# A change to a kernel

A Trainium2 kernel in Tile for eight cores. Each change is traced through the code before it is run; then its result is given, and at the end why.

## The inputs

From the reference program:

~~~python
kernel_name = 'mk_seq_preln_d1_jaxref_r4_102af7'
~~~

The reference program's inputs, by name, type and shape, before any split over the cores:

~~~text
L0_attn_x: bfloat16 [8, 512, 256]
L0_attn_qkv_w: bfloat16 [768, 256]
L0_attn_out_w: bfloat16 [256, 256]
L0_ffn_w1_w: bfloat16 [1024, 256]
L0_ffn_w1_s: bfloat16 [1024]
L0_ffn_w2_w: bfloat16 [1024, 256]
L0_ffn_w2_s: bfloat16 [1024]
L0_ffn_h1_w: bfloat16 [1024, 1024]
L0_ffn_h1_s: bfloat16 [1024]
L0_ffn_h2_w: bfloat16 [1024, 1024]
L0_ffn_h2_s: bfloat16 [1024]
L0_ffn_w3_w: bfloat16 [256, 1024]
L0_ffn_w3_s: bfloat16 [256]
~~~

## The kernel

This version passes the check below.

~~~python
import numpy as np
import concourse.bass as bass
import concourse.tile as tile
from concourse import mybir
from concourse.libnrt import PhysicalAddress, get_dma_mask_from_physical, logical_to_physical_core_id
BF = mybir.dt.bfloat16
F32 = mybir.dt.float32
I32 = mybir.dt.int32
E = mybir.EngineType
ACT = mybir.ActivationFunctionType
ALU = mybir.AluOpType
ALL = ("core_a", "core_b", "hbm")
def input_shard_spec():
    return {
        "L0_attn_x": (ALL, None, None),
        "L0_ffn_w1_w": (ALL, None),
        "L0_ffn_w1_s": (ALL,),
        "L0_ffn_w2_w": (ALL, None),
        "L0_ffn_w2_s": (ALL,),
        "L0_ffn_h1_w": (ALL, None),
        "L0_ffn_h1_s": (ALL,),
        "L0_ffn_h2_w": (ALL, None),
        "L0_ffn_h2_s": (ALL,),
        "L0_ffn_w3_w": (None, ALL),
    }
def _constants():
    import ml_dtypes
    ident = np.eye(128, dtype=np.float32)
    perm = np.zeros((128, 256), np.float32)
    for h in range(8):
        for d in range(16):
            perm[16 * h + d, 32 * h + d] = 1.0
        for i in range(8):
            perm[16 * h + 2 * i + 1, 32 * h + 16 + 2 * i] = -1.0
            perm[16 * h + 2 * i, 32 * h + 16 + 2 * i + 1] = 1.0
    p = np.arange(128)
    jm = ((p[:, None] // 32 == p[None, :] // 32) & (p[:, None] % 16 == p[None, :] % 16)).astype(np.float32)
    diag = (p[:, None] <= p[None, :]).astype(np.float32)
    prev = (p[:, None] >= p[None, :]).astype(np.float32)
    prev0 = np.maximum(prev, (p[:, None] < 4).astype(np.float32))
    inv = (1.0 / np.float32(10000.0) ** (np.arange(0, 16, 2, dtype=np.float32) / np.float32(16))).astype(np.float32)
    ang = (np.arange(512, dtype=np.float32)[None, :] * inv[p % 8][:, None]).astype(np.float32)
    trig = np.where((p % 32 < 16)[:, None], np.cos(ang), np.sin(ang)).astype(np.float32)
    t, h = np.arange(4), np.arange(16)
    km = (4 * t[None, :, None] + p[:, None, None] // 32 == h[None, None, :]).astype(np.float32)
    km = np.repeat(km[..., None], 4, 3).reshape(128, 256)
    vm = np.repeat((p[:, None] // 4 == h[None, :]).astype(np.float32)[..., None], 17, 2).reshape(128, 272)
    sel = (p[:, None] == (np.arange(64) % 4)[None, :]).astype(np.float32)
    first = np.concatenate([ident, perm * 0.25, perm], 1)
    ones = np.ones((128, 128), np.float32)
    second = np.concatenate([trig, jm, diag, prev0, diag, prev, diag, prev, diag, km, vm, sel, ones], 1)
    return first.astype(ml_dtypes.bfloat16), second.astype(ml_dtypes.bfloat16)
def kernel(tc, ins, outs):
    nc = tc.nc
    out = outs[0]
    x = ins["L0_attn_x"]
    c1, c2 = _constants()
    c1_d = nc.inline_tensor(c1, name="const_first")
    c2_d = nc.inline_tensor(c2, name="const_second")
    groups = [list(range(8))]
    from contextlib import ExitStack
    with ExitStack() as es:
        sb = es.enter_context(tc.sbuf_pool(name="sb", bufs=1))
        wk = es.enter_context(tc.sbuf_pool(name="wk", bufs=2))
        pS = es.enter_context(tc.psum_pool(name="pS", bufs=2))
        pO = es.enter_context(tc.psum_pool(name="pO", bufs=2))
        pG = es.enter_context(tc.psum_pool(name="pG", bufs=2))
        def big(name):
            return pS.tile([128, 2, 512], F32, name=name, tag="s")
        def one(name, shape=(128, 512), dt=F32):
            return pG.tile(list(shape), dt, name=name, tag="g")
        def acc(name, shape=(128, 512), dt=F32):
            return pO.tile(list(shape), dt, name=name, tag="o")
        k1 = sb.tile([128, 640], BF, name="k1")
        xt = sb.tile([128, 4, 256], BF, name="xt")
        wq = sb.tile([128, 6, 256], BF, name="wq")
        k2 = sb.tile([128, 640], BF, name="k2")
        k3 = sb.tile([128, c2.shape[1] - 640], BF, name="k3")
        w12 = sb.tile([128, 2, 256], BF, name="w12")
        h1n = sb.tile([128, 1024], BF, name="h1n")
        h2n = sb.tile([128, 1024], BF, name="h2n")
        w3n = sb.tile([128, 2, 128], BF, name="w3n")
        scl = sb.tile([128, 4], BF, name="scl")
        scl3 = sb.tile([128, 2], BF, name="scl3")
        wo = sb.tile([128, 2, 256], BF, name="wo")
        xr = x[0].rearrange("(t p) e -> p t e", p=128)
        wqr = ins["L0_attn_qkv_w"].rearrange("(t p) e -> p t e", p=128)
        nc.sync.dma_start(out=xt[:, 0:2, :], in_=xr[:, 0:2, :])
        nc.scalar.dma_start(out=k1[:], in_=c1_d[:, :])
        nc.sync.dma_start(out=wq[:, 2:4, :], in_=wqr[:, 2:4, :])
        nc.scalar.dma_start(out=wq[:, 0:2, :], in_=wqr[:, 0:2, :])
        nc.sync.dma_start(out=k2[:], in_=c2_d[:, 0:640])
        nc.sync.dma_start(out=xt[:, 2:4, :], in_=xr[:, 2:4, :])
        nc.sync.dma_start(out=wq[:, 4:6, :], in_=wqr[:, 4:6, :])
        for i, n in enumerate(["w1_s", "w2_s", "h1_s", "h2_s"]):
            nc.sync.dma_start(out=scl[:, i : i + 1], in_=ins["L0_ffn_" + n].rearrange("(p o) -> p o", o=1))
        nc.sync.dma_start(out=w12[:, 0, :], in_=ins["L0_ffn_w1_w"][:, :])
        nc.sync.dma_start(out=w12[:, 1, :], in_=ins["L0_ffn_w2_w"][:, :])
        nc.sync.dma_start(out=k3[:], in_=c2_d[:, 640:])
        nc.sync.dma_start(out=h1n[:], in_=ins["L0_ffn_h1_w"][:, :])
        nc.sync.dma_start(out=scl3[:], in_=ins["L0_ffn_w3_s"].rearrange("(t p) -> p t", p=128))
        nc.sync.dma_start(out=h2n[:], in_=ins["L0_ffn_h2_w"][:, :])
        nc.sync.dma_start(out=w3n[:], in_=ins["L0_ffn_w3_w"].rearrange("(t p) e -> p t e", p=128))
        nc.sync.dma_start(out=wo[:], in_=ins["L0_attn_out_w"].rearrange("(t p) e -> p t e", p=128))
        ident = k1[:, 0:128]
        perms = [k1[:, 128:384], k1[:, 384:640]]
        trig = k2[:, 0:512]
        jm = k2[:, 512:640]
        maskA = k3[:, 0:384]
        maskB = k3[:, 384:896]
        kmask = k3[:, 896:1152].rearrange("p (t h g) -> p t h g", t=4, h=16)
        vmask = k3[0:64, 1152:1424]
        sel = k3[:, 1424:1488]
        ones = k3[:, 1488:1616]
        halfc = sb.tile([128, 4], F32, name="halfc")
        nc.gpsimd.memset(halfc[:], -0.5)
        zeros = sb.tile([128, 512], BF, name="zeros")
        nc.vector.memset(zeros[:], 0.0)
        wqT = [sb.tile([128, 2, 512], BF, name=f"wqT{i}") for i in range(2)]
        wvT = sb.tile([128, 2, 256], BF, name="wvT")
        woT = sb.tile([128, 2, 256], BF, name="woT")
        xn = sb.tile([128, 4, 256], BF, name="xn")
        xnT = [sb.tile([128, 2, 256], BF, name=f"xnT{i}") for i in range(2)]
        qT = sb.tile([128, 4, 512], BF, name="qT")
        kR = sb.tile([128, 4, 512], BF, name="kR")
        kT = sb.tile([128, 4, 512], BF, name="kT")
        v1 = sb.tile([128, 4, 16, 17], BF, name="v1")
        kg = sb.tile([128, 4, 16, 4], BF, name="kg")
        vg = sb.tile([64, 272], BF, name="vg")
        pgs = sb.tile([64, 256], BF, name="pgs")
        on = sb.tile([128, 4, 256], BF, name="on")
        rc = sb.tile([128, 4, 16], F32, name="rc")
        x2 = sb.tile([128, 4, 256], F32, name="x2")
        xn2 = sb.tile([128, 4, 256], BF, name="xn2")
        xn2T = sb.tile([128, 2, 512], BF, name="xn2T")
        hA = sb.tile([128, 8, 512], BF, name="hA")
        hB = sb.tile([128, 8, 512], BF, name="hB")
        hC = sb.tile([128, 8, 512], BF, name="hC")
        ob = sb.tile([128, 4, 256], BF, name="ob")
        send1 = sb.tile([128, 4, 128], BF, name="send1")
        send2 = sb.tile([128, 8, 128], BF, name="send2")
        send3 = sb.tile([128, 10, 128], BF, name="send3")
        every1 = sb.tile([128, 8, 4, 128], BF, name="every1")
        every2 = sb.tile([128, 8, 8, 128], BF, name="every2")
        every3 = sb.tile([128, 8, 10, 128], BF, name="every3")
        sclf = sb.tile([128, 4], F32, name="sclf")
        sclf3 = sb.tile([128, 2], F32, name="sclf3")
        def stats(src, n, tag):
            st = wk.tile([128, n, 6], F32, name="st", tag="st" + tag)
            mv = wk.tile([128, n, 2], F32, name="mv", tag="mv" + tag)
            rs = wk.tile([128, n], F32, name="rs", tag="rs" + tag)
            for i in range(n):
                nc.vector.bn_stats(out=st[:, i, :], in_=src(i))
            for i in range(n):
                nc.vector.bn_aggr(out=mv[:, i, :], in_=st[:, i, :])
            nc.vector.tensor_scalar(out=rs[:], in0=mv[:, :, 1], scalar1=1e-5, scalar2=None, op0=ALU.add)
            nc.gpsimd.tensor_tensor(out=rs[:], in0=rs[:], in1=halfc[:, 0:n], op=ALU.pow)
            return mv, rs
        def normalize(src, dst, mv, rs, n, eng=None):
            for i in range(n):
                (eng or nc.vector).tensor_scalar(
                    out=dst(i), in0=src(i), scalar1=mv[:, i, 0:1], scalar2=rs[:, i : i + 1],
                    op0=ALU.subtract, op1=ALU.mult,
                )
        def transposes(ps, blocks):
            for i, b in enumerate(blocks):
                nc.tensor.transpose(ps[:, i, :], b, ident)
        def qk_weights(qk):
            if qk:
                both = big("pw")
                ps = [both[:, 0, :], both[:, 1, :]]
            else:
                ps = [acc("pw0")[:], acc("pw1")[:]]
            for kt in range(2):
                for fb in range(2):
                    nc.tensor.matmul(
                        ps[kt][:, fb * 256 : fb * 256 + 256], lhsT=wq[:, 2 * qk + fb, kt * 128 : kt * 128 + 128],
                        rhs=perms[qk], start=True, stop=True,
                    )
            return ps
        def v_weights():
            ps = one("pwv", (128, 4, 128), BF)
            transposes(ps, [wq[:, 4 + fb, kt * 128 : kt * 128 + 128] for kt in range(2) for fb in range(2)])
            nc.scalar.copy(out=wvT[:].rearrange("p k (f c) -> p (k f) c", c=128), in_=ps[:])
        def x_transpose(hf):
            t0 = 2 * hf
            ps = one("pxT", (128, 4, 128), BF)
            transposes(ps, [xn[:, t0 + t, k * 128 : k * 128 + 128] for k in range(2) for t in range(2)])
            nc.vector.tensor_copy(out=xnT[hf][:], in_=ps[:].rearrange("p (k t) c -> p k (t c)", k=2))
        def rope(hf, qk, tp, ps):
            tok = slice(256 * hf, 256 * hf + 256)
            dst = kR if qk else qT
            for j in range(2):
                for kt in range(2):
                    c = (2 * tp + j) * 128
                    nc.tensor.matmul(ps[:, j, :], lhsT=wqT[qk][:, kt, c : c + 128], rhs=xnT[hf][:, kt, :],
                                     start=kt == 0, stop=kt == 1)
            nc.vector.tensor_tensor(out=dst[:, 2 * tp : 2 * tp + 2, tok], in0=ps,
                                    in1=trig[:, tok].unsqueeze(1).to_broadcast([128, 2, 256]), op=ALU.mult)
        def pair_sum(hf, tp):
            tok = slice(256 * hf, 256 * hf + 256)
            ps = one("pk", (128, 2, 256))
            for j in range(2):
                nc.tensor.matmul(ps[:, j, :], lhsT=jm, rhs=kR[:, 2 * tp + j, tok], start=True, stop=True)
            nc.scalar.copy(out=kT[:, 2 * tp : 2 * tp + 2, tok], in_=ps[:])
        def values(hf):
            t0 = 2 * hf
            ps = one("pv", (128, 2, 256))
            for t in range(2):
                for kt in range(2):
                    nc.tensor.matmul(ps[:, t, :], lhsT=xnT[hf][:, kt, t * 128 : t * 128 + 128], rhs=wvT[:, kt, :],
                                     start=kt == 0, stop=kt == 1)
            nc.scalar.copy(out=v1[:, t0 : t0 + 2, :, 0:16], in_=ps[:].rearrange("p t (h d) -> p t h d", d=16))
        def shard_blocks(blocks, dst, eng):
            ps = one("pwt", (128, len(blocks), 128), BF)
            transposes(ps, blocks)
            if eng is nc.scalar:
                nc.scalar.copy(out=dst, in_=ps[:])
            else:
                eng.tensor_copy(out=dst, in_=ps[:])
        def scale(dst, s, eng):
            eng.tensor_scalar(out=dst, in0=dst, scalar1=s, scalar2=None, op0=ALU.mult)
        def warm(dst):
            nc.tensor.matmul(dst, lhsT=zeros[:, 0:128], rhs=zeros[:], start=True, stop=True)
        S, P, O = {}, {}, {}
        def scores(i):
            hf, pi = divmod(i, 8)
            hq, pr = divmod(pi, 2)
            ps = S[i] = big("sc")
            if i < 3 or i >= 10:
                warm(ps[:, 0, :])
            for a in range(2):
                r = 2 * pr + a
                kap = kT[32 * r : 32 * r + 32, hq, :]
                qap = qT[32 * r : 32 * r + 32, hq, :]
                s = ps[:, a, :]
                if hf == 0:
                    nc.tensor.matmul(s[:, 0:256], lhsT=kap[:, 0:128], rhs=qap[:, 0:256], start=True, stop=True)
                    nc.tensor.matmul(s[:, 256:384], lhsT=kap[:, 128:256], rhs=qap[:, 128:256], start=True, stop=True)
                else:
                    nc.tensor.matmul(s[:, 0:128], lhsT=kap[:, 128:256], rhs=qap[:, 256:384], start=True, stop=True)
                    nc.tensor.matmul(s[:, 128:384], lhsT=kap[:, 256:384], rhs=qap[:, 256:512], start=True, stop=True)
                    nc.tensor.matmul(s[:, 384:512], lhsT=kap[:, 384:512], rhs=qap[:, 384:512], start=True, stop=True)
        def exps(i):
            n = 384 if i < 8 else 512
            P[i] = wk.tile([128, 2, 512], BF, name="pT", tag="pT", bufs=6)
            nc.scalar.activation(out=P[i][:, :, 0:n], in_=S[i][:, :, 0:n], func=ACT.Exp)
        def mask(i, eng):
            n = 384 if i < 8 else 512
            m = maskA if i < 8 else maskB
            eng.tensor_tensor(out=P[i][:, :, 0:n], in0=P[i][:, :, 0:n],
                              in1=m.unsqueeze(1).to_broadcast([128, 2, n]), op=ALU.mult)
        def weighted(i):
            hf, pi = divmod(i, 8)
            if pi == 0:
                O[hf] = [acc(f"o{t}", (128, 16, 17)) for t in range(2)]
                if hf == 1:
                    for t in range(2):
                        nc.tensor.matmul(O[1][t][:].rearrange("p h d -> p (h d)"), lhsT=pgs[:, 128 * t : 128 * t + 128],
                                         rhs=vg[:], start=True, stop=False, skip_group_check=True)
            if hf == 0:
                uses = [(0, 0, 0, True, True), (1, 0, 1, True, False), (1, 1, 2, False, True)]
            else:
                uses = [(0, 1, 0, False, False), (0, 2, 1, False, True), (1, 2, 2, False, False), (1, 3, 3, False, True)]
            for a in range(2):
                h = 2 * pi + a
                for t, kc, blk, st, sp in uses:
                    nc.tensor.matmul(O[hf][t][:, h, :], lhsT=P[i][:, a, blk * 128 : blk * 128 + 128], rhs=v1[:, kc, h, :],
                                     start=st, stop=sp, skip_group_check=True)
        def globals_kv():
            nc.vector.tensor_tensor(out=kg[:], in0=kT[:, :, 0:4].unsqueeze(2).to_broadcast([128, 4, 16, 4]), in1=kmask, op=ALU.mult)
            ps = one("pvg", (64, 272))
            nc.tensor.matmul(ps[:], lhsT=sel, rhs=v1[:, 0, :, :].rearrange("p h d -> p (h d)"), start=True, stop=True)
            nc.vector.tensor_tensor(out=vg[:], in0=ps[:], in1=vmask, op=ALU.mult)
        def globals_p():
            ps = one("pg", (64, 256))
            for t in range(4):
                nc.tensor.matmul(ps[:], lhsT=kg[:, t, :, :].rearrange("p h g -> p (h g)"), rhs=qT[:, t, 256:512], start=t == 0, stop=t == 3)
            nc.scalar.activation(out=pgs[:], in_=ps[:], func=ACT.Exp)
        def divide(hf):
            for t in range(2):
                g = 2 * hf + t
                nc.vector.reciprocal(out=rc[:, g, :], in_=O[hf][t][:, :, 16])
                nc.vector.tensor_tensor(
                    out=on[:, g, :].rearrange("p (h d) -> p h d", d=16), in0=O[hf][t][:, :, 0:16],
                    in1=rc[:, g, :].unsqueeze(2).to_broadcast([128, 16, 16]), op=ALU.mult)
        oT = [sb.tile([128, 2, 2, 128], BF, name=f"oT{i}") for i in range(2)]
        LN2 = {}
        def post_a(hf):
            ps = one("poT", (128, 4, 128), BF)
            transposes(ps, [on[:, 2 * hf + t, k * 128 : k * 128 + 128] for t in range(2) for k in range(2)])
            nc.vector.tensor_copy(out=oT[hf][:].rearrange("p t k c -> p (t k) c"), in_=ps[:])
        def post_b(hf):
            t0 = 2 * hf
            ps = one("py", (128, 2, 256))
            for t in range(2):
                for k in range(2):
                    nc.tensor.matmul(ps[:, t, :], lhsT=oT[hf][:, t, k, :], rhs=woT[:, k, :], start=k == 0, stop=k == 1)
            nc.vector.tensor_tensor(out=x2[:, t0 : t0 + 2, :], in0=ps[:], in1=xt[:, t0 : t0 + 2, :], op=ALU.add)
        def post_s(hf):
            LN2[hf] = stats(lambda i: x2[:, 2 * hf + i, :], 2, "p")
        def post_c(hf):
            t0 = 2 * hf
            normalize(lambda i: x2[:, t0 + i, :], lambda i: xn2[:, t0 + i, :], *LN2[hf], 2)
        def post_d(hf):
            t0 = 2 * hf
            ps = one("px2", (128, 4, 128), BF)
            transposes(ps, [xn2[:, t0 + t, k * 128 : k * 128 + 128] for k in range(2) for t in range(2)])
            nc.scalar.copy(out=xn2T[:, :, 256 * hf : 256 * hf + 256], in_=ps[:].rearrange("p (k t) c -> p k (t c)", k=2))
        ZG = {}
        def gate_mm(hf, mp, alloc):
            tok = slice(256 * hf, 256 * hf + 256)
            z, g = ZG[hf, mp] = alloc()
            for dst, which in ((z, 0), (g, 1)):
                for j in range(2):
                    for kt in range(2):
                        nc.tensor.matmul(dst[:, j, :], lhsT=every1[:, 2 * mp + j, 2 * which + kt, :], rhs=xn2T[:, kt, tok],
                                         start=kt == 0, stop=kt == 1)
        UG = {}
        def gate_t(hf, mp, copy_g):
            z, g = ZG[hf, mp]
            th = wk.tile([128, 2, 256], BF, name="th", bufs=3)
            if copy_g:
                gs = wk.tile([128, 2, 256], BF, name="gs", bufs=4)
                nc.scalar.copy(out=gs[:], in_=g)
                g = gs[:]
            nc.scalar.activation(out=th[:], in_=z, func=ACT.Tanh, scale=0.5)
            UG[hf, mp] = z, g, th, copy_g
        def gate_u(hf, mp):
            z, g, th, copy_g = UG[hf, mp]
            u = wk.tile([128, 2, 256], BF if copy_g else F32, name="u", tag="ub" if copy_g else "u", bufs=3)
            nc.vector.scalar_tensor_tensor(out=u[:], in0=th[:], scalar=1.0, in1=z, op0=ALU.add, op1=ALU.mult)
            UG[hf, mp] = u, g
        def gate_h(hf, mp, eng):
            tok = slice(256 * hf, 256 * hf + 256)
            u, g = UG[hf, mp]
            eng.tensor_tensor(out=hA[:, 2 * mp : 2 * mp + 2, tok], in0=u[:], in1=g, op=ALU.mult)
        def gate(hf, mp):
            gate_t(hf, mp, False)
            gate_u(hf, mp)
            gate_h(hf, mp, nc.vector)
        def small_zg():
            return [one(n, (128, 2, 256))[:] for n in ("z", "gg")]
        def o_zg():
            return [acc(n, (128, 2, 256))[:] for n in ("zo", "go")]
        def big_zg():
            t = big("zg")
            return [t[:, i, :].rearrange("p (a b) -> p a b", a=2) for i in range(2)]
        def layer(ev, src, dst, tok, mps=range(4)):
            n = tok.stop - tok.start
            for mp in mps:
                ps = big("ph")
                for j in range(2):
                    for kt in range(8):
                        nc.tensor.matmul(ps[:, j, 0:n], lhsT=ev[:, 2 * mp + j, kt, :], rhs=src[:, kt, tok], start=kt == 0, stop=kt == 7)
                nc.scalar.activation(out=dst[:, 2 * mp : 2 * mp + 2, tok], in_=ps[:, :, 0:n], func=ACT.Gelu)
        def last_mm(t, ps, kts):
            for kt in kts:
                nc.tensor.matmul(ps[:], lhsT=hC[:, kt, 128 * t : 128 * t + 128],
                                 rhs=every3[:, kt, 8:10, :].rearrange("p a b -> p (a b)"), start=kt == 0, stop=kt == 7)
        def last_add(t, ps):
            nc.vector.tensor_tensor(out=ob[:, t, :], in0=ps[:], in1=x2[:, t, :], op=ALU.add)
        def h1_part(ps, mp, q):
            for j in range(2):
                for kt in (2 * q, 2 * q + 1):
                    nc.tensor.matmul(ps[:, mp % 2, 256 * j : 256 * j + 256], lhsT=every2[:, 2 * mp + j, kt, :], rhs=hA[:, kt, 0:256],
                                     start=kt == 0, stop=kt == 7, skip_group_check=True)
        def check_sums():
            le = wk.tile([128, 64], F32, name="le")
            ok = wk.tile([128, 64], BF, name="ok")
            r = rc[:].rearrange("p t h -> p (t h)")
            nc.vector.tensor_scalar(out=le[:], in0=r, scalar1=1e24, scalar2=None, op0=ALU.is_le)
            nc.vector.scalar_tensor_tensor(out=ok[:], in0=r, scalar=1e-24, in1=le[:], op0=ALU.is_ge, op1=ALU.mult)
            return ok
        def count_sums(ok):
            cnt = sb.tile([128, 1], I32, name="cnt")
            ps = one("pc", (128, 64))
            nc.tensor.matmul(ps[:], lhsT=ones, rhs=ok[:], start=True, stop=True)
            with nc.allow_low_precision("counts up to 8192"):
                nc.vector.tensor_reduce(out=cnt[:], in_=ps[:], op=ALU.add, axis=mybir.AxisListType.X)
            return cnt
        def gelu_table():
            one_ = wk.tile([128, 1], BF, name="gt")
            nc.scalar.activation(out=one_[:], in_=halfc[:, 0:1], func=ACT.Gelu)
        def redo():
            bias = wk.tile([128, 4, 512], BF, name="bias", bufs=1)
            pick = wk.tile([128, 4], BF, name="pick", bufs=1)
            nc.gpsimd.memset(bias[:], 0.0)
            for t in range(4):
                nc.gpsimd.affine_select(out=bias[:, t, :], in_=bias[:, t, :], compare_op=ALU.is_ge, fill=-1e30,
                                        base=128 * t, channel_multiplier=1, pattern=[[-1, 512]])
                if t:
                    nc.gpsimd.affine_select(out=bias[:, t, 4:512], in_=bias[:, t, 4:512], compare_op=ALU.is_ge, fill=-1e30,
                                            base=4 - 128 * t + 128, channel_multiplier=-1, pattern=[[1, 508]])
            nc.vector.memset(pick[:], 0.0)
            for r in range(4):
                nc.vector.memset(pick[32 * r : 32 * r + 32, r : r + 1], 1.0)
            kS = wk.tile([128, 512], BF, name="kS", bufs=1)
            qS = wk.tile([128, 512], BF, name="qS", bufs=1)
            vS = wk.tile([128, 4, 17], BF, name="vS", bufs=1)
            pr = wk.tile([128, 1], F32, name="pr", bufs=1)
            qt = wk.tile([128, 128], BF, name="qt", bufs=1)
            sm = wk.tile([128, 512], F32, name="sm", bufs=1)
            mx = wk.tile([128, 1], F32, name="mx", bufs=1)
            pb = wk.tile([128, 512], BF, name="pb", bufs=1)
            pq = wk.tile([128, 4, 128], BF, name="pq", bufs=1)
            iv = wk.tile([128, 1], F32, name="iv", bufs=1)
            with tc.For_i(0, 4, 1) as i:
                nc.vector.tensor_copy(out=kS[:].unsqueeze(1), in_=kT[:, bass.ds(i, 1), :])
                with tc.For_i(0, 4, 1) as r:
                    nc.vector.tensor_copy(out=pr[:], in_=pick[:, bass.ds(r, 1)])
                    nc.vector.tensor_scalar(out=qS[:].unsqueeze(1), in0=qT[:, bass.ds(i, 1), :], scalar1=pr[:], scalar2=None, op0=ALU.mult)
                    nc.vector.tensor_copy(out=vS[:], in_=v1[:].rearrange("p t h d -> p t (h d)")[:, :, bass.ds(i * 68 + r * 17, 17)])
                    with tc.For_i(0, 4, 1) as t:
                        nc.vector.tensor_copy(out=qt[:], in_=qS[:, bass.ds(t * 128, 128)])
                        sp = acc("sq")
                        nc.tensor.matmul(sp[:], lhsT=qt[:], rhs=kS[:], start=True, stop=True)
                        nc.vector.tensor_tensor(out=sm[:].unsqueeze(1), in0=sp[:].unsqueeze(1), in1=bias[:, bass.ds(t, 1), :], op=ALU.add)
                        nc.vector.tensor_reduce(out=mx[:], in_=sm[:], op=ALU.max, axis=mybir.AxisListType.X, negate=True)
                        nc.scalar.activation(out=pb[:], in_=sm[:], func=ACT.Exp, bias=mx[:], scale=1.0)
                        tp = one("pbT", (128, 4, 128), BF)
                        transposes(tp, [pb[:, 128 * c : 128 * c + 128] for c in range(4)])
                        nc.vector.tensor_copy(out=pq[:], in_=tp[:])
                        op = acc("op", (128, 17))
                        for c in range(4):
                            nc.tensor.matmul(op[:], lhsT=pq[:, c, :], rhs=vS[:, c, :], start=c == 0, stop=c == 3)
                        nc.vector.reciprocal(out=iv[:], in_=op[:, 16:17])
                        nc.vector.tensor_scalar(out=on[:].rearrange("p t e -> p (t e)")[:, bass.ds(t * 256 + i * 64 + r * 16, 16)],
                                                in0=op[:, 0:16], scalar1=iv[:], scalar2=None, op0=ALU.mult)
            tm = wk.tile([128, 256], BF, name="tm", bufs=1)
            tT = wk.tile([128, 2, 128], BF, name="tT", bufs=1)
            xf = wk.tile([128, 256], F32, name="xf", bufs=1)
            with tc.For_i(0, 4, 1) as t:
                nc.vector.tensor_copy(out=tm[:].unsqueeze(1), in_=on[:, bass.ds(t, 1), :])
                ps = one("poT", (128, 2, 128), BF)
                transposes(ps, [tm[:, 128 * k : 128 * k + 128] for k in range(2)])
                nc.vector.tensor_copy(out=tT[:], in_=ps[:])
                py = acc("py", (128, 256))
                for k in range(2):
                    nc.tensor.matmul(py[:], lhsT=tT[:, k, :], rhs=woT[:, k, :], start=k == 0, stop=k == 1)
                nc.vector.tensor_tensor(out=xf[:].unsqueeze(1), in0=py[:].unsqueeze(1), in1=xt[:, bass.ds(t, 1), :], op=ALU.add)
                nc.vector.tensor_copy(out=x2[:, bass.ds(t, 1), :], in_=xf[:].unsqueeze(1))
                mv, rs = stats(lambda i: xf[:], 1, "r")
                normalize(lambda i: xf[:], lambda i: tm[:], mv, rs, 1)
                ps = one("px2", (128, 2, 128), BF)
                transposes(ps, [tm[:, 128 * k : 128 * k + 128] for k in range(2)])
                nc.vector.tensor_copy(out=xn2T[:, :, bass.ds(t * 128, 128)], in_=ps[:])
            w1S = wk.tile([128, 4, 128], BF, name="w1S", bufs=1)
            th = wk.tile([128, 256], F32, name="thr", bufs=1)
            with tc.For_i(0, 8, 1) as m:
                nc.vector.tensor_copy(out=w1S[:].unsqueeze(1), in_=every1[:, bass.ds(m, 1), :, :])
                zg = one("zg", (128, 2, 256))
                for k in range(4):
                    nc.tensor.matmul(zg[:, k // 2, :], lhsT=w1S[:, k, :], rhs=xn2T[:, k % 2, 0:256], start=k % 2 == 0, stop=k % 2 == 1)
                nc.scalar.activation(out=th[:], in_=zg[:, 0, :], func=ACT.Tanh, scale=0.5)
                nc.vector.scalar_tensor_tensor(out=th[:], in0=th[:], scalar=1.0, in1=zg[:, 0, :], op0=ALU.add, op1=ALU.mult)
                nc.vector.tensor_tensor(out=hA[:, bass.ds(m, 1), 0:256], in0=th[:].unsqueeze(1), in1=zg[:, 1, :].unsqueeze(1), op=ALU.mult)
            w2S = wk.tile([128, 8, 128], BF, name="w2S", bufs=1)
            with tc.For_i(0, 8, 1) as m:
                nc.vector.tensor_copy(out=w2S[:].unsqueeze(1), in_=every2[:, bass.ds(m, 1), :, :])
                ph = acc("ph", (128, 256))
                for k in range(8):
                    nc.tensor.matmul(ph[:], lhsT=w2S[:, k, :], rhs=hA[:, k, 0:256], start=k == 0, stop=k == 7)
                nc.scalar.activation(out=hB[:, bass.ds(m, 1), 0:256], in_=ph[:].unsqueeze(1), func=ACT.Gelu)
            gelu_table()
        H1 = []
        lo, hi = slice(0, 256), slice(256, 512)
        order = es.enter_context(tc.manual_schedule(engines={E.PE, E.Activation, E.DVE, E.Pool}))
        weights = tc.collective(replica_groups=groups, shared_outs=[every1[:], every2[:], every3[:]], sems=3)
        cc = weights.__enter__()
        wps = one("warm")
        for i in range(7):
            warm(wps[:])
        ln = stats(lambda i: xt[:, i, :], 2, "a")
        pk = qk_weights(1)
        nc.scalar.copy(out=wqT[1][:, 0, :], in_=pk[0])
        nc.scalar.copy(out=wqT[1][:, 1, :], in_=pk[1])
        normalize(lambda i: xt[:, i, :], lambda i: xn[:, i, :], *ln, 2)
        x_transpose(0)
        pq_ = qk_weights(0)
        nc.scalar.copy(out=wqT[0][:, 0, :], in_=pq_[0])
        nc.vector.tensor_copy(out=wqT[0][:, 1, :], in_=pq_[1])
        nc.gpsimd.memset(v1[:, :, :, 16:17], 1.0)
        for qk in (1, 0):
            rope(0, qk, 0, big("pkq")[:, 0, :].rearrange("p (j c) -> p j c", j=2))
        rope(0, 1, 1, acc("pk1", (128, 2, 256))[:])
        v_weights()
        pair_sum(0, 0)
        rope(0, 0, 1, acc("pq1", (128, 2, 256))[:])
        scores(0)
        exps(0)
        ln_b = stats(lambda i: xt[:, 2 + i, :], 2, "b")
        values(0)
        scores(1)
        exps(1)
        pair_sum(0, 1)
        def prep_scales():
            nc.vector.tensor_copy(out=sclf[:], in_=scl[:])
            nc.vector.tensor_scalar(out=sclf[:, 1:2], in0=sclf[:, 1:2], scalar1=0.5, scalar2=None, op0=ALU.mult)
            nc.vector.tensor_copy(out=sclf3[:], in_=scl3[:])
        def scale_12():
            for i in range(2):
                scale(w12[:, i, :], sclf[:, i : i + 1], nc.gpsimd)
        def send_12():
            shard_blocks([w12[:, i, k * 128 : k * 128 + 128] for i in range(2) for k in range(2)], send1[:], nc.scalar)
        def scale_h1():
            scale(h1n[:], sclf[:, 2:3], nc.gpsimd)
        def scale_rest():
            scale(h2n[:], sclf[:, 3:4], nc.gpsimd)
            for i in range(2):
                scale(w3n[:, i, :], sclf3[:, i : i + 1], nc.gpsimd)
        def gate_all(hf, mp, alloc):
            gate_mm(hf, mp, alloc)
            gate(hf, mp)
        def send(i, e, src):
            inc = cc.remote_dma_broadcast_einops(
                e[:].rearrange("p r a b -> p r (a b)"), src[:].rearrange("p a b -> p (a b)"),
                remote_sem=cc.sems[i], repeat="R p f -> S p R f")
            cc.wait_inc(cc.sems[i], inc, acquire=[e[:]])
        def half_rope(qk, tp):
            return lambda: rope(1, qk, tp, one("pr", (128, 2, 256))[:])
        def shard_h(src, dst, eng):
            return lambda: shard_blocks([src[:, k * 128 : k * 128 + 128] for k in range(8)], dst, eng)
        def shard_w3():
            shard_blocks([w3n[:, i, :] for i in range(2)], send3[:, 8:10, :], nc.vector)
        def out_weights():
            shard_blocks([wo[:, fb, kt * 128 : kt * 128 + 128] for kt in range(2) for fb in range(2)],
                         woT[:].rearrange("p k (f c) -> p (k f) c", c=128), nc.scalar)
        def norm_b():
            normalize(lambda i: xt[:, 2 + i, :], lambda i: xn[:, 2 + i, :], *ln_b, 2)
        fill = {
            0: [norm_b, prep_scales, scale_12, scale_h1],
            1: [lambda: x_transpose(1)],
            2: [half_rope(1, 0), send_12, lambda: send(0, every1, send1), scale_rest],
            3: [half_rope(0, 0), lambda: pair_sum(1, 0)],
            4: [half_rope(1, 1)],
            5: [half_rope(0, 1), lambda: pair_sum(1, 1)],
            6: [lambda: values(1), globals_kv],
            7: [globals_p],
            8: [out_weights, shard_h(h1n, send2[:], nc.scalar), lambda: send(1, every2, send2)],
            9: [lambda: post_a(0)],
            10: [lambda: post_s(0)],
            11: [lambda: post_c(0), shard_h(h2n, send3[:, 0:8, :], nc.vector)],
            12: [lambda: post_d(0), shard_w3, lambda: send(2, every3, send3)],
            13: [lambda: gate_mm(0, 0, small_zg), lambda: gate_t(0, 0, True)],
            14: [lambda: gate_mm(0, 1, big_zg), lambda: gate_t(0, 1, True)],
            15: [lambda: gate_u(0, 0), lambda: gate_h(0, 0, nc.vector)],
        }
        late = {9}
        aside = (9, 12)
        for i in range(16):
            if i + 2 < 16:
                scores(i + 2)
            if i in late:
                for f in fill[i]:
                    f()
            if i >= 1:
                weighted(i - 1)
            if i == 9:
                post_b(0)
            if i not in aside:
                mask(i, nc.vector)
            if i + 1 in aside:
                mask(i + 1, nc.gpsimd)
            if i + 2 < 16:
                exps(i + 2)
            if i == 8:
                divide(0)
            if i not in late:
                for f in fill.get(i, []):
                    f()
        weights.__exit__(None, None, None)
        weighted(15)
        gate_mm(0, 2, small_zg)
        gate_t(0, 2, True)
        divide(1)
        H1.append(big("h1"))
        h1_part(H1[0], 0, 0)
        h1_part(H1[0], 1, 0)
        gate_u(0, 1)
        gate_h(0, 1, nc.vector)
        gate_mm(0, 3, o_zg)
        gate_t(0, 3, True)
        gelu_table()
        gate_u(0, 2)
        gate_h(0, 2, nc.vector)
        ok = check_sums()
        post_a(1)
        gate_u(0, 3)
        gate_h(0, 3, nc.vector)
        H1.append(big("h1"))
        h1_part(H1[1], 2, 0)
        h1_part(H1[1], 3, 0)
        cnt = count_sums(ok)
        post_b(1)
        post_s(1)
        for q in (1, 2):
            for mp in range(4):
                h1_part(H1[mp // 2], mp, q)
        post_c(1)
        for i in range(2):
            for j in range(2):
                h1_part(H1[i], 2 * i + j, 3)
            if i == 0:
                post_d(1)
            nc.scalar.activation(out=hB[:, 4 * i : 4 * i + 4, lo], in_=H1[i][:].rearrange("p m (a b) -> p (m a) b", a=2), func=ACT.Gelu)
        safe = nc.values_load(cnt[0:1, 0:1], min_val=0, max_val=8192)
        with tc.If(safe != 8192):
            redo()
        gate_all(1, 0, small_zg)
        gate_all(1, 1, o_zg)
        layer(every3, hB, hC, lo, [0])
        gate_all(1, 2, small_zg)
        layer(every3, hB, hC, lo, [1])
        gate_all(1, 3, o_zg)
        layer(every3, hB, hC, lo, [2, 3])
        allo = [sb.tile([128, n, 8, 256], BF, name=f"allo{i}") for i, n in enumerate((2, 1, 1))]
        for a in allo:
            nc.gpsimd.memset(a[:], 0.0)
        gather = tc.collective(replica_groups=groups, shared_outs=[a[:] for a in allo], sems=3)
        gc = gather.__enter__()
        def collect(parts):
            for arm in tc.SwitchCoreId([E.Pool], n=128):
                rank = arm.logical % 8
                to = logical_to_physical_core_id(arm.logical - rank, arm.node_id_4)
                pa = PhysicalAddress.from_phys(to, node_id=arm.node_id_4)
                mask_ = get_dma_mask_from_physical(int(arm) % 128, to)
                if rank:
                    for slot, tiles in parts:
                        for i, t in enumerate(tiles):
                            gc.remote_dma(allo[slot][:, i, rank, :], ob[:, t, :], remote_sem=gc.sems[slot],
                                          pid=pa.pnc, routing_id=pa.rid, dma_engine_mask=mask_)
                else:
                    n = 0
                    for r in range(1, 8):
                        src = logical_to_physical_core_id(arm.logical + r, arm.node_id_4)
                        n += bin(get_dma_mask_from_physical(src, to)).count("1")
                    gc.wait_entry_barrier(synchronizes=[allo[slot][:] for slot, _ in parts])
                    for slot, tiles in parts:
                        gc.wait_inc(gc.sems[slot], n * len(tiles), acquire=[allo[slot][:]])
            tail = len(parts) > 1
            for slot, tiles in parts:
                for i, t in enumerate(tiles):
                    rows = out[:, 128 * t : 128 * t + 128, :].rearrange("r p e -> p r e")
                    eng = nc.scalar if tail else nc.sync
                    eng.dma_start(out=rows[:, 0, :], in_=ob[:, t, :])
            for slot, tiles in parts:
                for i, t in enumerate(tiles):
                    rows = out[:, 128 * t : 128 * t + 128, :].rearrange("r p e -> p r e")
                    eng = nc.scalar if tail else nc.sync
                    nc.sync.dma_start(out=rows[:, 1:5, :], in_=allo[slot][:, i, 1:5, :])
                    eng.dma_start(out=rows[:, 5:8, :], in_=allo[slot][:, i, 5:8, :])
        for t in range(2):
            ps = one("pl", (128, 256))
            last_mm(t, ps, range(8))
            last_add(t, ps)
        collect([(0, [0, 1])])
        layer(every2, hA, hB, hi)
        layer(every3, hB, hC, hi)
        pl = [one("pl", (128, 256)) for t in range(2)]
        for t in range(2):
            last_mm(2 + t, pl[t], range(6))
        for t in range(2):
            last_mm(2 + t, pl[t], range(6, 8))
            last_add(2 + t, pl[t])
        collect([(1, [2]), (2, [3])])
        gather.__exit__(None, None, None)
~~~

## The check

Each version is built for the chip and then run in the instruction-level simulator with its race detector on. The run must end, and the outputs must be finite and agree with the reference within bounds. A version can fail by a data race, a semaphore race, a deadlock, NaN or inf, wrong values, a read of memory that it has not written, or a refusal by the build. The simulator fills memory that was never written with NaN and refuses most reads of bytes that still belong to an earlier tile. Tile gives a tile its slot at its first write; tiles of one tag take their slots in the order in which the code first writes them, while other ready work may be reordered; a deadlock over slots is found when the kernel is built.

## Change 1, to the kernel above

~~~diff
--- before.py
+++ after.py
@@ -153,8 +153,7 @@
                 nc.vector.bn_stats(out=st[:, i, :], in_=src(i))
             for i in range(n):
                 nc.vector.bn_aggr(out=mv[:, i, :], in_=st[:, i, :])
-            nc.vector.tensor_scalar(out=rs[:], in0=mv[:, :, 1], scalar1=1e-5, scalar2=None, op0=ALU.add)
-            nc.gpsimd.tensor_tensor(out=rs[:], in0=rs[:], in1=halfc[:, 0:n], op=ALU.pow)
+            nc.gpsimd.tensor_scalar(out=rs[:], in0=mv[:, :, 1], scalar1=1e-5, scalar2=-0.5, op0=ALU.add, op1=ALU.pow)
             return mv, rs
         def normalize(src, dst, mv, rs, n, eng=None):
             for i in range(n):
~~~

### Trace

1. The diff has one hunk, inside `stats`. It removes the DVE `tensor_scalar` that wrote `rs = var + 1e-5` and the Pool `tensor_tensor` that raised `rs` to `halfc` (-0.5). It adds one Pool `tensor_scalar` reading `mv[:, :, 1]` (F32, SBUF, shape [128, n], stride 2 elements) and writing `rs[:]` (F32, [128, n]) with `op0=ALU.add, scalar1=1e-5` and `op1=ALU.pow, scalar2=-0.5`. No PSUM bank, semaphore name, pool tag or shape changes.

2. Value. Old: `(var + 1e-5) ** (-0.5)`, in two instructions. New: op0 then op1 on the same element, `(var + 1e-5) pow -0.5`. The operand order of pow is stream value to the scalar, as in `normalize`, where `op0=ALU.subtract` gives `src - mean` and `op1=ALU.mult` follows. So base is variance plus epsilon and exponent is -0.5. Variance from `bn_aggr` is non-negative and 1e-5 is positive, so no NaN or inf arises. In the old form the intermediate was rounded to F32 in SBUF; the new intermediate is F32 inside the instruction, so any difference is at most of rounding size.

3. Is the operand legal for Pool? `mv` and `rs` come from `wk`, an `sbuf_pool`, so GpSimd touches no PSUM. Both are F32 on 128 partitions from partition 0. The input starts at byte 4 of `mv` and steps 8 bytes; this is element-aligned, and the 8-byte step does not exceed the step named for the GpSimd read slowdown. Does Pool take `tensor_scalar` with immediates? `scale(h1n[:], sclf[:, 2:3], nc.gpsimd)` runs `eng.tensor_scalar` on Pool with one operation in the kernel, and `ALU.pow` ran on Pool through `tensor_tensor`. The two-operation form with pow as second operation is new; `normalize` shows the two-operation signature on DVE. No printed line excludes the combination on Pool, and both halves are carried by Pool in the starting version.

4. Who writes `mv[:, :, 1]` before the read? `bn_aggr` writes `mv[:, i, :]` for i = 0..n-1 on DVE. For n=2 that is both rows, for n=1 (redo, tag "r") the single row. The Pool read of `mv` is therefore a DVE-to-Pool dependency; earlier the DVE `tensor_scalar` read `mv` and the Pool op read `rs`. Tile records RAW through tile access and emits the semaphore, so the edge moves from `rs` to `mv` and stays one wait on Pool.

5. Who reads `rs`? `normalize` takes `scalar2=rs[:, i : i + 1]` on DVE, after the Pool write; that Pool-to-DVE edge existed already. Formerly `rs` was first written by DVE, now by Pool. Tags "rsa", "rsb", "rsp", "rsr" have 2 buffers each: "a" and "b" are called once, "p" twice (hf 0 and 1), and "r" in the `For_i` body. No slot waits on a later allocation, and the slot order follows the same code order.

6. Can the manual schedule deadlock? `order` fixes program order on PE, Activation, DVE and Pool. At the first call DVE runs bn_stats, bn_aggr, and later `normalize` waits on Pool; Pool has memset of `halfc`, then the new op waiting on `bn_aggr`. At `ln_b`, Pool's op waits on DVE bn_aggr, which depends on the `xt` DMA. At i=10, `post_s(0)`: Pool has the earlier mask for 9 and later the mask for i=12; its op needs DVE stats on `x2`, which need `post_b(0)`, which needs `post_a(0)` and `woT`. None of these depends on a later Pool instruction. Removing a DVE instruction adds no edge. Inside `redo`, the Pool op in the loop waits on DVE as before.

7. `halfc` still has a user: `gelu_table` reads `halfc[:, 0:1]`, written by the memset on all 4 columns. The Pool read of `halfc` in `stats` is gone, so no read is left without a writer. A same-Pool RAW from memset to pow disappears with it.

8. Does a quadrant hazard enter? The two-input clause concerns VectorE; the new op is on GpSimd with one tensor input. Port sharing with DVE only blocks for time.

9. Weighing: no value, ordering, slot or memory fault was found. The riskiest new access is Pool's strided read of `mv[:, :, 1]`, closed by `nc.vector.bn_aggr(out=mv[:, i, :], ...)`, which writes every row first and is tracked by Tile. What remains is a refusal of the fused add-then-pow on Pool, for which no printed line gives a ground. The forecast is a pass.

Verdict before the run: it passes the check (chance of passing: 85 in 100).

### Result

The version was refused by the build.

~~~text
AssertionError: tensor_scalar on nc.gpsimd: op0=add and op1=pow must each be one of bypass, add, subtract, mult, max, min, is_equal, is_gt, is_ge, is_le, is_lt, the Pool engine's TENSOR_SCALAR op set (neuron-cc: NCC_IXCG966 "Instruction engine check failed (Pool)"; a bit-vector op pair is a Vector-engine-only form there, NCC_IBIR766). not_equal and the bit-vector ops run on nc.vector.tensor_scalar; divide, pow, mod and abs_max on neither engine's tensor_scalar
~~~

## Trying a fix

The message refuses `tensor_scalar` on `nc.gpsimd` with `op0=add` and `op1=pow`. `add` is in the Pool set that it lists, `pow` is not, and its last line rules `pow` out for `tensor_scalar` on the Vector engine too. The added line in `stats` set this off by folding the old Pool `tensor_tensor` power into the second operation of a `tensor_scalar`. The build stops at the instruction itself, so no order of events matters. The repair can keep both steps on Pool and give the power a form that Pool takes: `tensor_tensor` against `halfc[:, 0:n]`, which the starting version built and passed. The epsilon add can stay a Pool `tensor_scalar`. Moving the fused pair to DVE would be refused as well. The only other Pool `tensor_scalar` calls, through `scale`, use `mult`, which is listed.

~~~diff
--- before.py
+++ after.py
@@ -154,5 +154,6 @@
             for i in range(n):
                 nc.vector.bn_aggr(out=mv[:, i, :], in_=st[:, i, :])
-            nc.gpsimd.tensor_scalar(out=rs[:], in0=mv[:, :, 1], scalar1=1e-5, scalar2=-0.5, op0=ALU.add, op1=ALU.pow)
+            nc.gpsimd.tensor_scalar(out=rs[:], in0=mv[:, :, 1], scalar1=1e-5, scalar2=None, op0=ALU.add)
+            nc.gpsimd.tensor_tensor(out=rs[:], in0=rs[:], in1=halfc[:, 0:n], op=ALU.pow)
             return mv, rs
         def normalize(src, dst, mv, rs, n, eng=None):
~~~

Pool gets a single `add`, which the message lists, and then the `pow` form that passed before. Values match the starting version. The new read of `mv[:, :, 1]` on Pool waits for `bn_aggr`, and the second Pool instruction reads the same partitions of `rs` that the first wrote. No tile, slot or count changes, and no Pool wait points at later Pool work. The small risk is a race report on the moved edge. Chance of passing: 94 in 100.

The patched version passed the check.

The run confirms that the build accepts the epsilon add with its immediate and the strided `mv[:, :, 1]` read on Pool, followed by `pow` as `tensor_tensor`; the patched version was not run on a chip. The patch cures the fault for the check. Both writes of `rs` are on Pool, and DVE only reads it, in `normalize`. The fusion into one instruction is given up, and the read of `halfc` in `stats` returns.

## Why change 1 failed

The deciding rule is that Pool's `tensor_scalar` accepts a fixed set of operations, and each of its two operations must be in it, whatever the shapes or data. The rule comes from the build's message. Before the change the add ran as a DVE `tensor_scalar` and the power as a Pool `tensor_tensor`, with the exponent held in `halfc`, so no `tensor_scalar` carried the power.

On a chip. The build refuses this version, so no program exists and nothing reaches a chip.

The trace in hindsight. Step 3 went wrong. It raised the right question, "Does Pool take `tensor_scalar` with immediates?", then closed it with "`ALU.pow` ran on Pool through `tensor_tensor`" and "both halves are carried by Pool in the starting version". That assumed that an operation accepted in one instruction form is accepted in another on the same engine. The second statement is also false as it stands: in the starting version the epsilon add ran on `nc.vector`, and Pool carried only the power. Its other support, `scale(...)` on Pool, uses only `op0=ALU.mult` with a scalar from a tile column such as `sclf[:, 2:3]`, so it was no evidence about immediates either. The patched version shows that the immediate was not the obstacle. "No printed line excludes the combination" closed the step on the absence of a rule.

The code gave a sign. The kernel kept a whole tile of constants, `nc.gpsimd.memset(halfc[:], -0.5)`, to supply the exponent as a tensor, and no `tensor_scalar` in the starting version uses pow. That points to a restriction without proving it; the exact set is known only from the message.

Step 9 named the strided read of `mv[:, :, 1]` as the riskiest access and left the refusal as a remainder. The patched version keeps that read on Pool and passes, which bears out step 4 on the edge that moved to `mv`. The fused instruction itself never ran, so its value, reasoned in step 2, stayed untested.

To carry over. When a change puts an operation such as pow into a `tensor_scalar` on Pool, whatever form or engine it comes from, check each of `op0` and `op1` against the operations that form accepts; acceptance in another form on the same engine is no evidence.
